# A change to a kernel

A Trainium2 kernel in Tile for eight cores. Each change is traced through the code before it is run; then its result is given, and at the end why.

## The reference

~~~python
import numpy as np
import jax
import jax.numpy as jnp
def _softmax(x, axis=-1):
    return jax.nn.softmax(x, axis=axis)
def _gelu(x):
    return jax.nn.gelu(x, approximate=True)
def _silu(x):
    return jax.nn.silu(x)
def _sigmoid(x):
    return jax.nn.sigmoid(x)
def _layernorm(x, axis=-1, eps=1e-05):
    m = jnp.mean(x, axis=axis, keepdims=True)
    v = jnp.var(x, axis=axis, keepdims=True)
    return (x - m) / jnp.sqrt(v + eps)
def _scatter_add(tgt, idx, src, axis=0):
    return tgt.at[idx].add(src)
def _segment_sum(src, seg, n):
    return jax.ops.segment_sum(src, seg, n)
kernel_name = 'mk_seq_preln_d1_jaxref_r8_db6601'
def setup_float32(seed: int=0):
    np.random.seed(seed)
    _w = jnp.asarray
    def _L0_attn_setup():
        import math
        import jax, jax.numpy as jnp
        import numpy as np
        D_MODEL = 512
        N_HEADS = 32
        N_KV_HEADS = 8
        D_HEAD = D_MODEL // N_HEADS
        GROUP = N_HEADS // N_KV_HEADS
        ROPE = dict(rope_theta=500000.0, factor=32.0, hi_freq_factor=4.0, lo_freq_factor=1.0, original_context_length=1024)
        def _rope_cos_sin(head_dim, pos, dtype):
            idx = jnp.arange(0, head_dim, 2, dtype=jnp.float32) / head_dim
            freq = 1.0 / (2.0 * math.pi) * ROPE['rope_theta'] ** (-idx)
            factor, lo, hi = (ROPE['factor'], ROPE['lo_freq_factor'], ROPE['hi_freq_factor'])
            L0 = ROPE['original_context_length']
            freq_low, freq_high = (lo / L0, hi / L0)
            freq_scaled = jnp.where(freq < freq_low, freq / factor, freq)
            smooth = jnp.clip((L0 * freq - lo) / (hi - lo), 0.0, 1.0)
            freq_smooth = (1.0 - smooth) * (freq / factor) + smooth * freq
            is_mid = (freq >= freq_low) & (freq <= freq_high)
            freq = jnp.where(is_mid, freq_smooth, freq_scaled)
            phase = 2.0 * math.pi * pos.astype(jnp.float32)[:, None] * freq[None, :]
            emb = jnp.concatenate([phase, phase], axis=-1)
            return (jnp.cos(emb).astype(dtype), jnp.sin(emb).astype(dtype))
        def _rotate_half(x):
            h = x.shape[-1] // 2
            return jnp.concatenate([-x[..., h:], x[..., :h]], axis=-1)
        key = jax.random.key(0)
        ks = jax.random.split(key, 5)
        B, T = (1, 256)
        s = 0.02
        return {'resid': jax.random.normal(ks[0], (B, T, D_MODEL), jnp.float32), 'Wq': jax.random.normal(ks[1], (D_MODEL, D_MODEL), jnp.float32) * s, 'Wk': jax.random.normal(ks[2], (D_MODEL, N_KV_HEADS * D_HEAD), jnp.float32) * s, 'Wv': jax.random.normal(ks[3], (D_MODEL, N_KV_HEADS * D_HEAD), jnp.float32) * s, 'Wo': jax.random.normal(ks[4], (D_MODEL, D_MODEL), jnp.float32) * s}
    _L0_attn_in = _L0_attn_setup()
    def _L0_ffn_setup():
        import jax, jax.numpy as jnp
        import numpy as np
        D = 512
        F = 1376
        B, S = (4, 256)
        key = jax.random.key(0)
        k_x, k_g, k_u, k_d = jax.random.split(key, 4)
        scale = 0.02
        return {'x': jax.random.normal(k_x, (B, S, D), dtype=jnp.float32), 'W_gate': jax.random.normal(k_g, (F, D), dtype=jnp.float32) * scale, 'W_up': jax.random.normal(k_u, (F, D), dtype=jnp.float32) * scale, 'W_down': jax.random.normal(k_d, (D, F), dtype=jnp.float32) * scale}
    _L0_ffn_in = _L0_ffn_setup()
    _d = {'L0_attn_resid': _L0_attn_in['resid'], 'L0_attn_Wq': _L0_attn_in['Wq'], 'L0_attn_Wk': _L0_attn_in['Wk'], 'L0_attn_Wv': _L0_attn_in['Wv'], 'L0_attn_Wo': _L0_attn_in['Wo'], 'L0_ffn_W_gate': _L0_ffn_in['W_gate'], 'L0_ffn_W_up': _L0_ffn_in['W_up'], 'L0_ffn_W_down': _L0_ffn_in['W_down']}
    _x0 = _d['L0_attn_resid']
    _d['L0_attn_resid'] = jax.random.normal(jax.random.fold_in(jax.random.key(0), 1), (4, 512, 512), dtype=_x0.dtype)
    del _x0
    return _d
def reference_float32(L0_attn_resid, L0_attn_Wq, L0_attn_Wk, L0_attn_Wv, L0_attn_Wo, L0_ffn_W_gate, L0_ffn_W_up, L0_ffn_W_down):
    def _L0_attn_ref(resid, Wq, Wk, Wv, Wo):
        import math
        import jax, jax.numpy as jnp
        import numpy as np
        D_MODEL = 512
        N_HEADS = 32
        N_KV_HEADS = 8
        D_HEAD = D_MODEL // N_HEADS
        GROUP = N_HEADS // N_KV_HEADS
        ROPE = dict(rope_theta=500000.0, factor=32.0, hi_freq_factor=4.0, lo_freq_factor=1.0, original_context_length=1024)
        def _rope_cos_sin(head_dim, pos, dtype):
            idx = jnp.arange(0, head_dim, 2, dtype=jnp.float32) / head_dim
            freq = 1.0 / (2.0 * math.pi) * ROPE['rope_theta'] ** (-idx)
            factor, lo, hi = (ROPE['factor'], ROPE['lo_freq_factor'], ROPE['hi_freq_factor'])
            L0 = ROPE['original_context_length']
            freq_low, freq_high = (lo / L0, hi / L0)
            freq_scaled = jnp.where(freq < freq_low, freq / factor, freq)
            smooth = jnp.clip((L0 * freq - lo) / (hi - lo), 0.0, 1.0)
            freq_smooth = (1.0 - smooth) * (freq / factor) + smooth * freq
            is_mid = (freq >= freq_low) & (freq <= freq_high)
            freq = jnp.where(is_mid, freq_smooth, freq_scaled)
            phase = 2.0 * math.pi * pos.astype(jnp.float32)[:, None] * freq[None, :]
            emb = jnp.concatenate([phase, phase], axis=-1)
            return (jnp.cos(emb).astype(dtype), jnp.sin(emb).astype(dtype))
        def _rotate_half(x):
            h = x.shape[-1] // 2
            return jnp.concatenate([-x[..., h:], x[..., :h]], axis=-1)
        B, T, _ = resid.shape
        q = (resid @ Wq).reshape(B, T, N_HEADS, D_HEAD).transpose(0, 2, 1, 3)
        k = (resid @ Wk).reshape(B, T, N_KV_HEADS, D_HEAD).transpose(0, 2, 1, 3)
        v = (resid @ Wv).reshape(B, T, N_KV_HEADS, D_HEAD).transpose(0, 2, 1, 3)
        cos, sin = _rope_cos_sin(D_HEAD, jnp.arange(T), resid.dtype)
        cos = cos[None, None]
        sin = sin[None, None]
        q = q * cos + _rotate_half(q) * sin
        k = k * cos + _rotate_half(k) * sin
        qg = q.reshape(B, N_KV_HEADS, GROUP, T, D_HEAD)
        att = jnp.einsum('bhgqd,bhkd->bhgqk', qg.astype(jnp.float32), k.astype(jnp.float32)) / math.sqrt(D_HEAD)
        causal = jnp.tril(jnp.ones((T, T), dtype=bool))
        att = jnp.where(causal[None, None, None], att, -jnp.inf)
        probs = jax.nn.softmax(att, axis=-1).astype(resid.dtype)
        ctx = jnp.einsum('bhgqk,bhkd->bhgqd', probs, v)
        out = ctx.reshape(B, N_HEADS, T, D_HEAD).transpose(0, 2, 1, 3).reshape(B, T, D_MODEL)
        return out @ Wo
    def _L0_ffn_ref(x, W_gate, W_up, W_down):
        import jax, jax.numpy as jnp
        import numpy as np
        D = 512
        F = 1376
        B, S = (4, 256)
        out_shape = x.shape[:-1] + (W_down.shape[0],)
        xt = x.reshape(-1, x.shape[-1])
        up = xt @ W_up.T
        gate = jax.nn.silu(xt @ W_gate.T)
        y = gate * up @ W_down.T
        return y.reshape(out_shape)
    x = L0_attn_resid
    x = x + _L0_attn_ref(_layernorm(x, axis=-1), L0_attn_Wq, L0_attn_Wk, L0_attn_Wv, L0_attn_Wo)
    x = x + _L0_ffn_ref(_layernorm(x, axis=-1), L0_ffn_W_gate, L0_ffn_W_up, L0_ffn_W_down)
    return x
_drawn_inputs = setup_float32
def setup_float32(seed=0):
    import zlib
    import numpy as np
    out = dict(_drawn_inputs(seed))
    spreads = {}
    factors = {'L0_attn_Wq': 8.0, 'L0_attn_Wk': 8.0}
    for name, (base, spread) in spreads.items():
        noise = np.random.default_rng([zlib.crc32(name.encode()), seed]).standard_normal(out[name].shape)
        drawn = base * np.exp(spread * noise) if base else spread * noise
        out[name] = jnp.asarray(drawn.astype(out[name].dtype))
    for name, factor in factors.items():
        out[name] = (out[name] * factor).astype(out[name].dtype)
    return out
def setup_inputs():
    return {k: jnp.asarray(v).astype(jnp.bfloat16) for k, v in setup_float32(0).items()}
def reference(**inputs):
    out = reference_float32(**{k: v.astype(jnp.float32) for k, v in inputs.items()})
    return jax.tree.map(lambda v: v.astype(jnp.bfloat16), out)
~~~

## The kernel

This version passes the check below.

~~~python
import math
import ml_dtypes
import numpy as np
import concourse.bass as bass
from concourse import mybir
ACT = mybir.ActivationFunctionType
ALU = mybir.AluOpType
AX = mybir.AxisListType
BF = mybir.dt.bfloat16
F32 = mybir.dt.float32
NEG = -1.0e30
GROUPS = [list(range(8))]
FT = [128] * 10 + [96]
T_COS, T_SIN, T_CQ, T_MN = 0, 256, 512, 768
T_W = 896
SAFE = 1.0e30
C_ID, C_S, C_RM, C_K1, C_COS, C_SIN = 0, 128, 640, 644, 645, 1157
C_A, C_W = 645, 1669
def input_shard_spec():
    every = ("core_a", "core_b", "hbm")
    return {
        "L0_attn_resid": (("core_a", "core_b"), None, None),
        "L0_ffn_W_gate": (every, None),
        "L0_ffn_W_up": (every, None),
        "L0_ffn_W_down": (every, None),
    }
def _rope_tables(pos):
    theta, factor, hi, lo, l0 = 500000.0, 32.0, 4.0, 1.0, 1024
    f32 = np.float32
    idx = np.arange(0, 16, 2, dtype=f32) / f32(16)
    freq = (f32(1.0 / (2.0 * math.pi)) * np.power(f32(theta), -idx)).astype(f32)
    scaled = np.where(freq < f32(lo / l0), freq / f32(factor), freq)
    smooth = np.clip((f32(l0) * freq - f32(lo)) / f32(hi - lo), 0.0, 1.0).astype(f32)
    fsm = (1.0 - smooth) * (freq / f32(factor)) + smooth * freq
    mid = (freq >= f32(lo / l0)) & (freq <= f32(hi / l0))
    freq = np.where(mid, fsm, scaled).astype(f32)
    phase = (f32(2.0 * math.pi) * pos.astype(f32)[:, None] * freq[None, :]).astype(f32)
    emb = np.concatenate([phase, phase], axis=-1)
    return np.cos(emb), np.sin(emb)
def _shift(pos):
    return np.where(pos == 0, 0.0, np.where(pos < 16, 15.0, np.where(pos < 64, 35.0, 50.0)))
def _tables():
    t = np.zeros((2, 128, T_W), np.float32)
    m = np.zeros((2, 128, 256), np.float32)
    for h in range(2):
        i = np.arange(256)
        pos = 128 * (i // 64) + 64 * h + i % 64
        cos, sin = _rope_tables(pos)
        t[h, :, T_COS : T_COS + 256] = np.tile(cos.T, (8, 1))
        t[h, :, T_SIN : T_SIN + 256] = np.tile(sin.T, (8, 1))
        t[h, 16::32, T_CQ : T_CQ + 256] = -4.0 * _shift(pos)
        p, q = np.arange(128)[:, None], np.arange(128)[None, :] % 64
        m[h] = np.where(np.arange(256)[None, :] <= pos[0:128, None], 0.0, NEG)
        t[h, :, T_MN : T_MN + 128] = np.where(p <= 64 * h + q, 3.0e38, 0.0)
    c = np.zeros((128, C_W), np.float32)
    c[:, C_ID : C_ID + 128] = np.eye(128)
    rot = np.zeros((128, 128), np.float32)
    for g in range(8):
        for d in range(8):
            rot[16 * g + d + 8, 16 * g + d] = -1.0
            rot[16 * g + d, 16 * g + d + 8] = 1.0
    for s in range(2):
        sel = np.zeros((128, 128), np.float32)
        for g in range(s, 8, 2):
            for d in range(16):
                sel[16 * g + d, 32 * (g // 2) + d] = 1.0
        c[:, C_S + 256 * s : C_S + 256 * s + 128] = sel
        c[:, C_S + 256 * s + 128 : C_S + 256 * s + 256] = rot @ sel
    for gi in range(4):
        c[32 * gi : 32 * gi + 32, C_RM + gi] = 1.0
    c[16::32, C_K1] = 1.0
    cos, sin = _rope_tables(np.arange(512))
    c[:, C_COS : C_COS + 512] = np.tile(cos.T, (8, 1))
    c[:, C_SIN : C_SIN + 512] = np.tile(sin.T, (8, 1))
    return tuple(a.astype(ml_dtypes.bfloat16) for a in (t, c, m))
def kernel(tc, ins, outs):
    nc = tc.nc
    x = ins["L0_attn_resid"]
    wq, wk, wv, wo = (ins["L0_attn_W" + n] for n in "qkvo")
    wg, wu, wd = (ins["L0_ffn_W_" + n] for n in ("gate", "up", "down"))
    out = outs[0]
    tab_np, con_np, msk_np = _tables()
    tab_d = nc.inline_tensor(tab_np, name="rope_and_masks")
    con_d = nc.inline_tensor(con_np, name="constants")
    msk_d = nc.inline_tensor(msk_np, name="causal_mask")
    with (
        tc.sbuf_pool(name="sb", bufs=1) as sb,
        tc.sbuf_pool(name="wk2", bufs=2) as w2,
        tc.sbuf_pool(name="wk4", bufs=4) as w4,
        tc.psum_pool(name="psc", bufs=1) as psc,
        tc.psum_pool(name="ps2", bufs=2) as ps2,
        tc.psum_pool(name="psm", bufs=3) as psm,
    ):
        xt = sb.tile([128, 4, 512], BF, name="xt")
        con = sb.tile([128, C_W], BF, name="con")
        wq_s = sb.tile([128, 4, 512], BF, name="wq_s")
        wk_s = sb.tile([128, 4, 128], BF, name="wk_s")
        wv_s = sb.tile([128, 4, 128], BF, name="wv_s")
        wo_s = sb.tile([128, 4, 512], BF, name="wo_s")
        wgn = sb.tile([128, 2, 2, 512], BF, name="wgn")
        wdn = sb.tile([64, 1376], BF, name="wdn")
        tab = sb.tile([128, T_W], BF, name="tab")
        xo = sb.tile([128, 2, 512], BF, name="xo")
        nhalf = sb.tile([128, 4], F32, name="nhalf")
        nc.gpsimd.memset(nhalf[:], -0.5)
        warm = sb.tile([128, 512], BF, name="warm")
        nc.vector.memset(warm[:], 0.0)
        nc.sync.dma_start(out=xt[:, 0, :], in_=x[0, 0:128, :])
        nc.scalar.dma_start(out=xt[:, 1, :], in_=x[0, 128:256, :])
        nc.sync.dma_start(out=wk_s[:], in_=wk.rearrange("(p k) n -> p k n", p=128))
        nc.sync.dma_start(out=con[:, 0:C_A], in_=con_d[:, 0:C_A])
        nc.scalar.dma_start(out=wq_s[:], in_=wq.rearrange("(p k) n -> p k n", p=128))
        nc.scalar.dma_start(out=con[:, C_A:], in_=con_d[:, C_A:])
        nc.sync.dma_start(out=xt[:, 2:4, :], in_=x[0, 256:512, :].rearrange("(j p) d -> p j d", p=128))
        nc.scalar.dma_start(out=wgn[:, 0, 0, :], in_=wg[0:128, :])
        nc.scalar.dma_start(out=wgn[0:44, 0, 1, :], in_=wg[128:172, :])
        h = nc.sync.snap(nc.sync.partition_id() % 2)
        nc.sync.dma_start(out=tab[:], in_=tab_d[bass.ds(h, 1)].rearrange("o p w -> (o p) w"))
        nc.sync.dma_start(out=wgn[:, 1, 0, :], in_=wu[0:128, :])
        nc.sync.dma_start(out=wgn[0:44, 1, 1, :], in_=wu[128:172, :])
        nc.sync.dma_start(out=wdn[:], in_=wd[:, :])
        nc.sync.dma_start(out=wv_s[:], in_=wv.rearrange("(p k) n -> p k n", p=128))
        for jj in range(2):
            nc.sync.dma_start(
                out=xo[64 * jj : 64 * jj + 64, :, :],
                in_=x.rearrange("o (t jj two p) d -> two jj p (o t) d", two=2, p=64, jj=2)[bass.ds(h, 1), jj].rearrange(
                    "o p t d -> (o p) t d"
                ),
            )
        nc.sync.dma_start(out=wo_s[:], in_=wo.rearrange("(k p) n -> p k n", p=128))
        msk = sb.tile([128, 256], BF, name="msk")
        nc.sync.dma_start(out=msk[:], in_=msk_d[bass.ds(h, 1)].rearrange("o p w -> (o p) w"))
        ident = con[:, C_ID : C_ID + 128]
        def warmup(n):
            pw = psc.tile([128, 512], F32, name="cx")
            for _ in range(n):
                nc.tensor.matmul(pw[:], lhsT=warm[:, 0:128], rhs=warm[:], start=True, stop=True)
        vaug = sb.tile([128, 4, 8, 17], BF, name="vaug")
        nc.gpsimd.memset(vaug[:], 1.0)
        mine = sb.tile([128, 2080], BF, name="mine")
        nc.gpsimd.memset(mine[96:128, 2016:2080], 0.0)
        wall = sb.tile([128, 8, 2080], BF, name="wall")
        left = sb.tile([128, 2, 4, 8, 44], BF, name="left")
        pd = []
        for i in range(3):
            t_ = sb.tile([128, 4, 256], BF, name=f"pd{i}")
            nc.vector.memset(t_[:, :, 0:64], 0.0)
            pd.append(t_)
        rmask = sb.tile([128, 5], F32, name="rmask")
        class Norm:
            def __init__(self, srcs, dsts):
                self.srcs, self.dsts, self.n = srcs, dsts, len(srcs)
                self.st = w4.tile([128, 2, 6], F32, name="st")
                self.mv = w4.tile([128, 2, 2], F32, name="mv")
                self.rs = w4.tile([128, 2], F32, name="rs")
            def stats(self, i):
                nc.vector.bn_stats(out=self.st[:, i, :], in_=self.srcs[i])
                nc.vector.bn_aggr(out=self.mv[:, i, :], in_=self.st[:, i, :])
            def power(self):
                n = self.n
                nc.vector.tensor_scalar(
                    out=self.rs[:, 0:n], in0=self.mv[:, 0:n, 1], scalar1=1e-5, scalar2=None, op0=ALU.add
                )
                nc.gpsimd.tensor_tensor(out=self.rs[:, 0:n], in0=self.rs[:, 0:n], in1=nhalf[:, 0:n], op=ALU.pow)
            def apply(self, eng=nc.vector):
                for i in range(self.n):
                    eng.tensor_scalar(
                        out=self.dsts[i],
                        in0=self.srcs[i],
                        scalar1=self.mv[:, i, 0:1],
                        scalar2=self.rs[:, i : i + 1],
                        op0=ALU.subtract,
                        op1=ALU.mult,
                    )
        xT = sb.tile([128, 4, 4, 128], BF, name="xT")
        qa = sb.tile([128, 2, 2, 4, 128], BF, name="qa")
        kz = sb.tile([128, 4, 2, 512], BF, name="kz")
        wq_v = sb.tile([128, 4, 4, 128], BF, name="wq_v")
        class Half:
            def __init__(self, t):
                self.t = t
                self.xn = w2.tile([128, 2, 512], BF, name="xn")
                self.ln = Norm([xt[:, 2 * t, :], xt[:, 2 * t + 1, :]], [self.xn[:, 0, :], self.xn[:, 1, :]])
            def transpose(self, i, copy):
                pt = psm.tile([128, 4, 128], BF, name="mm")
                for k in range(4):
                    nc.tensor.transpose(pt[:, k, :], self.xn[:, i, :].rearrange("p (c k) -> p k c", k=4)[:, k], ident)
                copy(out=xT[:, :, 2 * self.t + i, :], in_=pt[:])
            def kproj(self):
                self.pk = psm.tile([128, 256], F32, name="mm")
                for k in range(4):
                    nc.tensor.matmul(
                        self.pk[:],
                        lhsT=wk_s[:, k, :],
                        rhs=xT[:, k, 2 * self.t : 2 * self.t + 2, :].rearrange("p j q -> p (j q)"),
                        start=k == 0,
                        stop=k == 3,
                    )
            def kab(self):
                self.ab = w2.tile([128, 2, 256], BF, name="abk")
                for r, o in ((0, C_COS + 256 * self.t), (1, C_SIN + 256 * self.t)):
                    nc.vector.tensor_tensor(out=self.ab[:, r], in0=self.pk[:], in1=con[:, o : o + 256], op=ALU.mult)
            def selk(self):
                pp = psm.tile([128, 2, 256], F32, name="mm")
                for s in range(2):
                    for r in range(2):
                        o = C_S + 256 * s + 128 * r
                        nc.tensor.matmul(
                            pp[:, s, :], lhsT=con[:, o : o + 128], rhs=self.ab[:, r], start=r == 0, stop=r == 1
                        )
                self.kp = w2.tile([128, 2, 256], BF, name="kp")
                nc.scalar.activation(out=self.kp[:], in_=pp[:], func=ACT.Identity, bias=rmask[:, 4:5], scale=1.0)
            def kzs(self, gi, eng=nc.vector):
                eng.tensor_scalar(
                    out=kz[:, gi, :, 256 * self.t : 256 * self.t + 256],
                    in0=self.kp[:],
                    scalar1=rmask[:, gi : gi + 1],
                    scalar2=None,
                    op0=ALU.mult,
                )
            def qproj(self):
                self.pq = psm.tile([128, 4, 128], F32, name="mm")
                for hh in range(4):
                    for k in range(4):
                        nc.tensor.matmul(
                            self.pq[:, hh, :],
                            lhsT=wq_v[:, k, hh],
                            rhs=xT[:, k, 2 * self.t : 2 * self.t + 2, bass.ds(hq, 64)],
                            start=k == 0,
                            stop=k == 3,
                        )
                self.qraw = w2.tile([128, 4, 128], BF, name="qraw")
                nc.scalar.copy(out=self.qraw[:], in_=self.pq[:])
            def qab_(self, eng=nc.vector):
                self.qab = w2.tile([128, 2, 4, 128], BF, name="abq")
                for r, o in ((0, T_COS + 128 * self.t), (1, T_SIN + 128 * self.t)):
                    eng.tensor_tensor(
                        out=self.qab[:, r],
                        in0=self.qraw[:],
                        in1=tab[:, o : o + 128].unsqueeze(1).broadcast_to([128, 4, 128]),
                        op=ALU.mult,
                    )
            def selq(self):
                self.ps = []
                for s in range(2):
                    ps = psm.tile([128, 4, 128], F32, name="mm")
                    for r in range(2):
                        o = C_S + 256 * s + 128 * r
                        nc.tensor.matmul(
                            ps.rearrange("p a q -> p (a q)"),
                            lhsT=con[:, o : o + 128],
                            rhs=self.qab[:, r].rearrange("p a q -> p (a q)"),
                            start=r == 0,
                            stop=r == 1,
                        )
                    self.ps.append(ps)
            def qas(self, s):
                o = T_CQ + 128 * self.t
                nc.vector.tensor_tensor(
                    out=qa[:, self.t, s],
                    in0=self.ps[s][:],
                    in1=tab[:, o : o + 128].unsqueeze(1).broadcast_to([128, 4, 128]),
                    op=ALU.add,
                )
            def vproj(self):
                t = self.t
                pv = psm.tile([128, 2, 128], F32, name="mm")
                for i in range(2):
                    for k in range(4):
                        nc.tensor.matmul(
                            pv[:, i, :], lhsT=xT[:, k, 2 * t + i, :], rhs=wv_s[:, k, :], start=k == 0, stop=k == 3
                        )
                return lambda: nc.scalar.copy(
                    out=vaug[:, 2 * t : 2 * t + 2].rearrange("p j g e -> p (j g) e")[:, :, 0:16],
                    in_=pv.rearrange("p j (g d) -> p (j g) d", g=8),
                )
        def weights_gu(i, copy):
            pa = ps2.tile([128, 4, 256], BF, name="sc")
            for k in range(4):
                nc.tensor.transpose(pa[:, k, 0:128], wgn[:, i, 0, 128 * k : 128 * k + 128], ident)
            for k in range(4):
                nc.tensor.transpose(pa[:, k, 128:172], wgn[0:44, i, 1, 128 * k : 128 * k + 128], ident[0:44, 0:44])
            return lambda: copy(
                out=mine[:, 688 * i : 688 * i + 688].rearrange("p (k f) -> p k f", k=4), in_=pa[:, :, 0:172]
            )
        dstd = mine[:, 1376:2080].rearrange("p (i d) -> p i d", i=11)
        wdv = wdn.rearrange("p (r f) -> p r f", r=8)
        stg = sb.tile([64, 352], BF, name="stg")
        def weights_dn():
            pa = psm.tile([128, 11, 64], BF, name="mm")
            for i in range(11):
                src = wdv[:, i, 0:128] if i < 8 else stg[:, 128 * (i - 8) : min(128 * (i - 7), 352)]
                nc.tensor.transpose(pa[0 : FT[i], i, :], src, ident[0:64, 0:64])
            def evac():
                nc.scalar.mul(out=dstd[:, 0:10, :], in_=pa[:, 0:10], mul=0.5)
                nc.scalar.mul(out=dstd[0:96, 10, :], in_=pa[0:96, 10], mul=0.5)
            return evac
        def gather():
            with tc.collective(replica_groups=GROUPS, shared_outs=[wall[:]], sems=1) as cc:
                inc = cc.remote_dma_broadcast_einops(wall[:], mine[:], remote_sem=cc.sems[0], repeat="R p f -> S p R f")
                cc.wait_inc(cc.sems[0], inc, acquire=[wall[:]])
            for w in range(2):
                nc.gpsimd.tensor_copy(
                    out=left[:, w],
                    in_=wall[:, :, 688 * w : 688 * w + 688].rearrange("p r (k f) -> p k r f", k=4)[:, :, :, 128:172],
                )
        ctxn = sb.tile([128, 2, 512], BF, name="ctxn")
        rng = sb.tile([128, 4, 16], F32, name="rng")
        state = {"pd": 0}
        state.update(cx=None, pend=None)
        def context(t, s, gi, ptiles, pt):
            g = 2 * gi + s
            nc.vector.tensor_tensor(
                out=pt[:, :, 64:192],
                in0=pt[:, :, 64:192],
                in1=tab[:, T_MN : T_MN + 128].unsqueeze(1).broadcast_to([128, 4, 128]),
                op=ALU.min,
            )
            if gi == 0:
                state["cx"] = psc.tile([128, 16, 17], F32, name="cx")
            cx = state["cx"]
            for hh in range(4):
                for kb, p in enumerate(ptiles):
                    nc.tensor.matmul(
                        cx[:, 4 * gi + hh, :],
                        lhsT=p[:, hh, :],
                        rhs=vaug[:, kb, g, :],
                        start=kb == 0,
                        stop=kb == len(ptiles) - 1,
                    )
            if gi < 3:
                return
            rc = w2.tile([128, 16], F32, name="rc")
            nc.vector.reciprocal(out=rc[:], in_=cx[:, :, 16])
            nc.vector.tensor_tensor(out=rng[:, 2 * t + s, :], in0=cx[:, :, 16], in1=rc[:], op=ALU.max)
            nc.vector.tensor_tensor(
                out=ctxn[:, t, :].rearrange("p (gi s e) -> p gi s e", gi=4, s=2)[:, :, s, :].rearrange(
                    "p gi (hh d) -> p gi hh d", hh=4
                ),
                in0=cx[:, :, 0:16].rearrange("p (gi hh) d -> p gi hh d", gi=4),
                in1=rc.rearrange("p (gi hh) -> p gi hh", gi=4).unsqueeze(3).broadcast_to([128, 4, 4, 16]),
                op=ALU.mult,
            )
        def flush():
            if state["pend"]:
                context(*state["pend"])
                state["pend"] = None
        def step(t, s, gi):
            ptiles = []
            if t:
                sc = ps2.tile([128, 1024], F32, name="sc")
                for kb in range(2):
                    nc.tensor.matmul(
                        sc[:, 512 * kb : 512 * kb + 512],
                        lhsT=kz[:, gi, s, 128 * kb : 128 * kb + 128],
                        rhs=qa[:, t, s].rearrange("p a q -> p (a q)"),
                        start=True,
                        stop=True,
                    )
                p = w4.tile([128, 2, 4, 128], BF, name="p")
                nc.scalar.activation(out=p.rearrange("p k h q -> p (k h q)"), in_=sc[:], func=ACT.Exp, scale=0.25)
                ptiles += [p[:, 0], p[:, 1]]
            k0 = kz[:, gi, s, 256 * t : 256 * t + 128]
            k1 = kz[:, gi, s, 256 * t + 128 : 256 * t + 256]
            sd = ps2.tile([128, 3, 256], F32, name="sc")
            for i, (kk, q0) in enumerate(((k1, 64), (k0, 0), (k0, 64))):
                nc.tensor.matmul(sd[:, i], lhsT=kk, rhs=qa[:, t, s, :, q0 : q0 + 64], start=True, stop=True)
            pt = pd[state["pd"] % 3]
            state["pd"] += 1
            nc.scalar.activation(
                out=pt[:, :, 64:256].rearrange("p h (b q) -> p b h q", b=3),
                in_=sd.rearrange("p b (h q) -> p b h q", h=4),
                func=ACT.Exp,
                scale=0.25,
            )
            flush()
            ptiles += [pt[:, :, 128:256], pt[:, :, 0:128]]
            state["pend"] = (t, s, gi, ptiles, pt)
        y = sb.tile([128, 2, 512], BF, name="y")
        recv = sb.tile([128, 2, 8, 512], BF, name="recv")
        def tail(t, again=False):
            ctxT = w2.tile([128, 4, 128], BF, name="ctxT")
            pt = psm.tile([128, 4, 128], BF, name="mm")
            for k in range(4):
                nc.tensor.transpose(pt[:, k, :], ctxn[:, t, 128 * k : 128 * k + 128], ident)
            nc.vector.tensor_copy(out=ctxT[:], in_=pt[:])
            po = psm.tile([128, 512], F32, name="mm")
            for k in range(4):
                nc.tensor.matmul(po[:], lhsT=ctxT[:, k, :], rhs=wo_s[:, k, :], start=k == 0, stop=k == 3)
            yield
            x1 = w2.tile([128, 512], F32, name="x1")
            nc.vector.tensor_tensor(out=x1[:], in0=po[:], in1=xo[:, t, :], op=ALU.add)
            x2 = w2.tile([128, 512], BF, name="x2")
            ln = Norm([x1[:]], [x2[:]])
            ln.stats(0)
            ln.power()
            ln.apply()
            x2T = w2.tile([128, 4, 128], BF, name="x2T")
            pt = psm.tile([128, 4, 128], BF, name="mm")
            for k in range(4):
                nc.tensor.transpose(pt[:, k, :], x2[:, 128 * k : 128 * k + 128], ident)
            nc.vector.tensor_copy(out=x2T[:], in_=pt[:])
            yield
            hT = w2.tile([128, 11, 128], BF, name="hT")
            py = psm.tile([128, 512], F32, name="mm")
            def down(i0, i1):
                for i in range(i0, i1):
                    m = FT[i]
                    nc.tensor.matmul(
                        py[:],
                        lhsT=hT[0:m, i, :],
                        rhs=wall[0:m, :, 1376 + 64 * i : 1376 + 64 * i + 64],
                        start=i == 0,
                        stop=i == 10,
                    )
            groups = ((0, 2), (2, 4), (4, 6), (6, 8), (8, 10), (10, 11))
            for n_, (i0, i1) in enumerate(groups):
                m, n = FT[i0], i1 - i0
                if t or n_ >= 4:
                    pgu = ps2.tile([128, 2, 2, 128], F32, name="sc")
                else:
                    pgu = psm.tile([128, 2, 2, 128], F32, name="mm")
                for w in range(2):
                    for i in range(i0, i1):
                        for k in range(4):
                            if i < 8:
                                lt = wall[:, i, 688 * w + 172 * k : 688 * w + 172 * k + 128]
                            else:
                                lt = left[:, w, k].rearrange("p r f -> p (r f)")[:, 128 * (i - 8) : 128 * (i - 8) + FT[i]]
                            nc.tensor.matmul(
                                pgu[0:m, w, i - i0, :], lhsT=lt, rhs=x2T[:, k, :], start=k == 0, stop=k == 3
                            )
                th = w2.tile([128, 2, 128], BF, name="th")
                ga = w2.tile([128, 2, 128], BF, name="ga")
                nc.scalar.activation(out=th[0:m, 0:n], in_=pgu[0:m, 0, 0:n], func=ACT.Tanh, scale=0.5)
                if n_:
                    down(*groups[n_ - 1])
                nc.vector.scalar_tensor_tensor(
                    out=ga[0:m, 0:n], in0=th[0:m, 0:n], scalar=1.0, in1=pgu[0:m, 0, 0:n], op0=ALU.add, op1=ALU.mult
                )
                nc.vector.tensor_tensor(out=hT[0:m, i0:i1, :], in0=ga[0:m, 0:n], in1=pgu[0:m, 1, 0:n], op=ALU.mult)
                yield
            down(*groups[-1])
            nc.vector.tensor_tensor(out=y[:, t, :], in0=py[:], in1=x1[:], op=ALU.add)
            with tc.collective(replica_groups=GROUPS, shared_outs=[recv[:, t]], sems=1) as cc:
                inc = cc.remote_dma_broadcast_einops(
                    recv[:, t], y[:, t, :], remote_sem=cc.sems[0], repeat="R p f -> S p R f"
                )
                cc.wait_inc(cc.sems[0], inc, acquire=[recv[:, t]])
            ov = out.rearrange("b (t jj h p) d -> t jj h p b d", t=2, jj=2, h=2)
            for jj in range(2):
                for hh in range(2):
                    (nc.gpsimd if again else nc.sync).dma_start(
                        out=ov[t, jj, hh],
                        in_=recv[64 * jj : 64 * jj + 64, t].rearrange("p (b h) d -> h p b d", h=2)[hh],
                    )
        E = mybir.EngineType
        pcopy = nc.gpsimd.tensor_copy
        h0, h1 = Half(0), Half(1)
        with tc.manual_schedule(engines={E.PE, E.DVE, E.Activation, E.Pool}):
            hq = nc.tensor.snap(64 * (nc.tensor.partition_id() % 2))
            warmup(11)
            h0.ln.stats(0)
            h0.ln.stats(1)
            h0.ln.power()
            h0.ln.apply()
            nc.vector.tensor_copy(out=rmask[:], in_=con[:, C_RM : C_RM + 5])
            for k in range(4):
                (pcopy if k % 2 else nc.scalar.copy)(
                    out=wq_v[:, k].rearrange("p hh (g e) -> p hh g e", g=8),
                    in_=wq_s[:, k, :].rearrange("p (g hh e) -> p hh g e", g=8, hh=4),
                )
            h0.transpose(0, nc.scalar.copy)
            h0.transpose(1, nc.vector.tensor_copy)
            warmup(1)
            h0.kproj()
            h0.qproj()
            h0.kab()
            pcopy(out=stg.rearrange("p (r f) -> p r f", r=8), in_=wdv[:, :, 128:172])
            h1.ln.stats(0)
            e0 = weights_gu(0, nc.scalar.copy)
            h0.selk()
            h0.qab_()
            e0()
            e1 = weights_gu(1, nc.scalar.copy)
            h0.selq()
            h0.kzs(0)
            h0.kzs(1)
            e1()
            h0.qas(0)
            step(0, 0, 0)
            v0 = h0.vproj()
            v0()
            h1.ln.stats(1)
            h1.ln.power()
            h0.qas(1)
            h0.kzs(2)
            h0.kzs(3)
            step(0, 0, 1)
            h1.ln.apply()
            dn = weights_dn()
            step(0, 0, 2)
            dn()
            h1.transpose(0, nc.vector.tensor_copy)
            h1.transpose(1, nc.scalar.copy)
            step(0, 0, 3)
            h1.kproj()
            h1.kab()
            h1.qproj()
            step(0, 1, 0)
            h1.selk()
            v1 = h1.vproj()
            h1.qab_()
            step(0, 1, 1)
            h1.selq()
            h1.kzs(0)
            step(0, 1, 2)
            v1()
            h1.qas(0)
            h1.kzs(1)
            step(0, 1, 3)
            h1.kzs(2)
            h1.kzs(3)
        gather()
        h1.qas(1)
        def drive(gen, n):
            for _ in range(n):
                next(gen, None)
        t0, t1 = tail(0), tail(1)
        for i in range(8):
            step(1, i // 4, i % 4)
            if i >= 2:
                drive(t0, 1)
        flush()
        drive(t1, 2)
        okp = sb.tile([128, 65], F32, name="okp")
        ok = sb.tile([128, 16], BF, name="ok")
        oks = sb.tile([128, 8, 16], BF, name="oks")
        nc.gpsimd.memset(ok[:], 1.0)
        nc.vector.tensor_scalar(
            out=okp[:, 0:64], in0=rng.rearrange("p a b -> p (a b)"), scalar1=SAFE, scalar2=None, op0=ALU.is_le
        )
        nc.vector.tensor_reduce(out=ok[:, 0:1], in_=okp[:, 0:64], axis=AX.X, op=ALU.min)
        with tc.collective(replica_groups=GROUPS, shared_outs=[oks[:]], sems=1) as cc:
            inc = cc.remote_dma_broadcast_einops(oks[:], ok[:], remote_sem=cc.sems[0], repeat="R p f -> S p R f")
            cc.wait_inc(cc.sems[0], inc, acquire=[oks[:]])
        drive(t0, 99)
        drive(t1, 4)
        nc.vector.tensor_reduce(out=okp[:, 64:65], in_=oks.rearrange("p r f -> p (r f)"), axis=AX.X, op=ALU.min)
        one = sb.tile([128, 1], F32, name="one")
        nc.vector.memset(one[:], 1.0)
        pc = psc.tile([128, 16, 17], F32, name="cx")
        nc.tensor.matmul(pc[0:1, 0, 0:1], lhsT=okp[:, 64:65], rhs=one[:], start=True, stop=True)
        flag = sb.tile([1, 1], mybir.dt.int32, name="flag")
        nc.vector.tensor_scalar(out=flag[:], in0=pc[0:1, 0, 0:1], scalar1=127.5, scalar2=None, op0=ALU.is_lt)
        drive(t1, 99)
        def true_max():
            ident32 = sb.tile([128, 128], F32, name="ident32")
            nc.vector.tensor_copy(out=ident32[:], in_=ident)
            dm = sb.tile([128, 4, 32], F32, name="dm")
            nc.vector.memset(dm[:], 0.0)
            for t in range(2):
                n = 256 * (t + 1)
                for s in range(2):
                    for hh in range(4):
                        for gi in range(4):
                            ps = psm.tile([128, 512], F32, name="mm")
                            nc.tensor.matmul(ps[:, 0:n], lhsT=qa[:, t, s, hh, :], rhs=kz[:, gi, s, 0:n], start=True, stop=False)
                            nc.tensor.matmul(ps[:, n - 256 : n], lhsT=ident, rhs=msk[:], start=False, stop=True)
                            nc.vector.tensor_reduce(
                                out=dm[:, gi, 16:17], in_=ps[:, 0:n], axis=AX.X, op=ALU.max, negate=True
                            )
                        pt = psm.tile([128, 128], F32, name="mm")
                        nc.tensor.transpose(pt[:], dm.rearrange("p g e -> p (g e)"), ident32[:])
                        nc.vector.tensor_tensor(
                            out=qa[:, t, s, hh, :], in0=qa[:, t, s, hh, :], in1=pt[:], op=ALU.add
                        )
        bad = nc.values_load(flag[:], engines=(E.PE, E.DVE, E.Activation, E.Pool))
        with tc.If(bad != 0):
            true_max()
            for t in range(2):
                for i in range(8):
                    step(t, i // 4, i % 4)
                flush()
                drive(tail(t, True), 99)
~~~

## The check

Each version is built for the chip and then run in the instruction-level simulator with its race detector on. The run must end, and the outputs must be finite and agree with the reference within bounds. A version can fail by a data race, a semaphore race, a deadlock, NaN or inf, wrong values, a read of memory that it has not written, or a refusal by the build. The simulator fills memory that was never written with NaN and refuses most reads of bytes that still belong to an earlier tile. Tile gives a tile its slot at its first write; tiles of one tag take their slots in the order in which the code first writes them, while other ready work may be reordered; a deadlock over slots is found when the kernel is built. The race detector takes semaphore waits and drains, with what follows from them, as order. Queue order serves between TensorE's matmuls and transposes, except in the row-tile case below; on another engine it does not order a compute instruction's write after an earlier compute instruction's read, whatever the distance. It also counts as data races, when nothing orders them, two engines on one PSUM bank and 32-partition quadrant, reads included; two matmuls from different row tiles of one tiling mode into one bank and quadrant; and two Pool instructions in which different Q7 cores both read or both write the same 16 partitions, the cores being counted from each operand's start partition. A wait on an engine's compute instruction covers its earlier compute instructions. Most reads of SBUF or PSUM bytes last written under another tensor's name are refused, padding included.

## Change 1, to the kernel above

~~~diff
--- before.py
+++ after.py
@@ -38,7 +38,7 @@
     emb = np.concatenate([phase, phase], axis=-1)
     return np.cos(emb), np.sin(emb)
 def _shift(pos):
-    return np.where(pos == 0, 0.0, np.where(pos < 16, 15.0, np.where(pos < 64, 35.0, 50.0)))
+    return np.where(pos == 0, 0.0, np.where(pos < 16, 15.0, np.where(pos < 64, 35.0, 22)))
 def _tables():
     t = np.zeros((2, 128, T_W), np.float32)
     m = np.zeros((2, 128, 256), np.float32)
@@ -331,8 +331,10 @@
             if gi < 3:
                 return
             rc = w2.tile([128, 16], F32, name="rc")
-            nc.vector.reciprocal(out=rc[:], in_=cx[:, :, 16])
-            nc.vector.tensor_tensor(out=rng[:, 2 * t + s, :], in0=cx[:, :, 16], in1=rc[:], op=ALU.max)
+            den = w2.tile([128, 16], F32, name="den")
+            nc.vector.tensor_scalar(out=den[:], in0=cx[:, :, 16], scalar1=1e-37, scalar2=None, op0=ALU.max)
+            nc.vector.reciprocal(out=rc[:], in_=den[:])
+            nc.vector.tensor_tensor(out=rng[:, 2 * t + s, :], in0=den[:], in1=rc[:], op=ALU.max)
             nc.vector.tensor_tensor(
                 out=ctxn[:, t, :].rearrange("p (gi s e) -> p gi s e", gi=4, s=2)[:, :, s, :].rearrange(
                     "p gi (hh d) -> p gi hh d", hh=4
~~~

### Trace

1. Hunks. Hunk 1: `_shift` gives 22 in place of 50.0 for positions 64 and up; it feeds `tab` columns `T_CQ`, then `qa` rows 16, 48, 80, 112. Hunk 2: `context` gains `den`, a `[128, 16]` F32 tile of pool `w2` (2 slots), read from the PSUM tag "cx"; `rc` and `rng` are now formed from `den`.

2. Table value. `t[h, 16::32, ...] = -4.0 * _shift(pos)` gives -88 instead of -200, exact in bf16. Mixed int and float in `np.where` yields float. The selection matrices fill rows 0-15 of each 32, so row 16 of `qa` holds -88 alone; `kp` adds `rmask[:, 4:5]`, 1 on that row, and `kzs` keeps one 32-row group. A score is qk - 88, and `scale=0.25` gives exp(qk/4 - 22). The factor exp(-22) is constant over a row's keys and cancels in the division by the denominator, so the shift alone changes no value while nothing overflows.

3. Question: does exp overflow? Weights 0.02 × 8 over 512 normalised inputs give q and k entries a deviation near 3.62; qk/4 over 16 dims deviates by about 13.1. Roughly 16.5 million causal pairs have position 64 or more. A tail estimate for a sum of 16 products of normals gives about 0.5 expected pairs above 91 and about 0.005 above 110. fp32 exp overflows near 88.7, that is at qk/4 near 110.7. Overflow at allowed keys is unlikely. Masked diagonal entries are capped by `op=ALU.min` against 0 in `T_MN`, which turns even inf into 0 before the matmul.

4. Question: underflow? A row of 65 or more keys has a maximum well above -47, so exp(max - 22) stays far above 1e-30. Lowering the shift moves this side away from trouble.

5. Safety window. `SAFE` is 1e30, ln about 69.1. The old accepted log-sum range was about -19 to 119; it becomes -47 to 91. By step 3 some row may pass 91, perhaps an even chance. Then `okp` has a 0, `ok` is broadcast, each core's minimum over `oks` is 0 on that partition, the ones-matmul gives less than 128, and `flag` is 1 on every core. All cores branch alike, so collectives inside `tc.If` match.

6. Is the branch right? `true_max` computes the negated row maximum of the shifted scores plus `msk` into column 16 of each 32-group of `dm`, transposes it, and adds it to `qa` row 16. Zeros go to the other rows. bf16 rounding of that row is shared by all keys of a row, so it cancels. For t=0, n=256 and the mask covers keys 0-255; for t=1, n=512 and the mask covers 256-511. `step` then rebuilds the probabilities, and future keys that exceed the maximum are again capped at 0. Allowed sums lie near 1 to 512. `tail(t, True)` rewrites `out`. How the context orders the second DMA and remote writes after the first pass is not printed beyond `tc.collective`; Tile tracks the DMA's accesses.

7. Hunk 2 operands. The added `tensor_scalar` has one PSUM input, strided `cx[:, :, 16]`, an fp32 immediate and an SBUF output: legal on VectorE. 1e-37 is above the smallest normal fp32, and its reciprocal 1e37 is finite. `reciprocal` and the `rng` op now read SBUF only. The last multiply still has one PSUM input, `cx`, and `rc` from SBUF.

8. Does the clamp hide a bad row? A zero sum gives `den` 1e-37 and `rc` 1e37; `rng` is 1e37, above 1e30, so it is flagged. An inf sum passes the max as inf and is flagged too. Zero numerators times 1e37 give 0 where inf gave NaN.

9. Slots and order. `den` is written after `rc` is declared and before `rc` is first written; tags differ. All accesses of `den` are VectorE. Contexts finish in turn: the first takes slot 0, the second slot 1, the third reuses slot 0 after two VectorE reads that precede it in program order. Tile emits the waits for read-after-write and slot release; no cycle forms inside `manual_schedule`. Growth is two tiles of 64 bytes per partition. `cx` keeps the later multiply as its last reader, so its release is unchanged.

10. Weighing. No certain fault was found. The riskiest point is the lowered window: data may cross 91 and take the `tc.If` path, which lines of `true_max` close for values. Next is overflow above 110, which is improbable. The expectation is a pass.

Verdict before the run: it passes the check (chance of passing: 79 in 100).

### Result

The version passed the check.

## Why change 1 passed

A near version produced NaN or inf:

~~~text
concourse.bass_interp.WorkerFailure: Worker process crashed during simulation: 1 (exit code 1), 2 (exit code 1), 3 (exit code 1), 4 (exit code 1), 5 (exit code 1), 6 (exit code 1), 7 (exit code 1), 8 (exit code 1)
Worker 1 raised bass_rust.NonfiniteError: rc_423 has 1024 nonfinite elements, 50%
(The other workers' errors are in this exception's `raised`, and on stderr.)
~~~

From that version to this one:

~~~diff
--- before.py
+++ after.py
@@ -39,5 +39,5 @@
     return np.cos(emb), np.sin(emb)
 def _shift(pos):
-    return np.where(pos == 0, 0.0, np.where(pos < 16, 15.0, np.where(pos < 64, 35.0, 600)))
+    return np.where(pos == 0, 0.0, np.where(pos < 16, 15.0, np.where(pos < 64, 35.0, 22)))
 def _tables():
     t = np.zeros((2, 128, T_W), np.float32)
@@ -332,6 +332,8 @@
                 return
             rc = w2.tile([128, 16], F32, name="rc")
-            nc.vector.reciprocal(out=rc[:], in_=cx[:, :, 16])
-            nc.vector.tensor_tensor(out=rng[:, 2 * t + s, :], in0=cx[:, :, 16], in1=rc[:], op=ALU.max)
+            den = w2.tile([128, 16], F32, name="den")
+            nc.vector.tensor_scalar(out=den[:], in0=cx[:, :, 16], scalar1=1e-37, scalar2=None, op0=ALU.max)
+            nc.vector.reciprocal(out=rc[:], in_=den[:])
+            nc.vector.tensor_tensor(out=rng[:, 2 * t + s, :], in0=den[:], in1=rc[:], op=ALU.max)
             nc.vector.tensor_tensor(
                 out=ctxn[:, t, :].rearrange("p (gi s e) -> p gi s e", gi=4, s=2)[:, :, s, :].rearrange(
~~~

The easiest place to break was the denominator at `cx[:, :, 16]`. The shift enters as exp(qk/4 - shift), a factor common to all keys of a row, so it cancels in the division as long as the sum is neither zero nor inf. In the near version the shift was 600: qk/4 would have to come near 500 to leave anything, so every row with position 64 or more summed to exactly 0, and `reciprocal` read `cx` directly and gave inf. The message fits by count: `rc` is `[128, 16]`, 2048 elements, and 1024 nonfinite is half. With t=0, 64 of the 128 queries have position 128·jj + 64·h + p of 64 or more on the h=0 cores (those with jj=1); 64 × 16 = 1024.

Two things differ. 22 in place of 600 keeps the sums well above zero, and `scalar1=1e-37 ... op0=ALU.max` bounds `den`, so `rc` is at most 1e37 even for a zero sum. Such a row still exceeds `SAFE` in `rng` and sends the run into `tc.If(bad != 0)`. Which of the two changes alone would suffice was not run. The deciding rule, that a nonfinite intermediate such as `rc` here, which later VectorE instructions read, stops the run, comes from the message.

On a chip. No chip run of this version is shown, and a pass in the simulator leaves that open.

The trace in hindsight. The forecast was right. Steps 2 and 4 decided it: the shift cancels and the sums do not underflow; step 8 covers the clamp. Recounted: -4 × 22 = -88; the old accepted log-sum range -19 to 119 becomes -47 to 91; `den` adds two slots of 64 bytes. Step 3's `min` on an inf and step 8's flag for an inf sum hold as arithmetic only: the near run stopped at a nonfinite `rc`, and if `pt` and `den` are checked as `rc` was, an inf there ends the run before the `min` or the flag can act. The pass settles that no nonfinite value stopped this run. It does not show whether a row passed 91 and the `tc.If` arm ran; step 5's even chance was an estimate. Step 6 left the second pass's order to the tool rather than to a printed line.

To carry over. When a softmax's fixed shift is changed, check that every row's sum stays nonzero and finite before its reciprocal, and that a clamp on the sum still leaves a bad row outside the fallback's accepted window.
